# Ordering repairs in the hand-synchronised four-chunk Mamba/FFN pipeline: Vector-engine reuse of scan buffers, the sync queue's load order, and the spacers after register-valued waits

A Trainium2 kernel in raw Bass, reviewed for correctness before it was run.

## The reference

~~~python
import numpy as np
import jax
import jax.numpy as jnp
def _softmax(x, axis=-1):
    return jax.nn.softmax(x, axis=axis)
def _gelu(x):
    return jax.nn.gelu(x, approximate=True)
def _silu(x):
    return jax.nn.silu(x)
def _sigmoid(x):
    return jax.nn.sigmoid(x)
def _layernorm(x, axis=-1, eps=1e-05):
    m = jnp.mean(x, axis=axis, keepdims=True)
    v = jnp.var(x, axis=axis, keepdims=True)
    return (x - m) / jnp.sqrt(v + eps)
def _scatter_add(tgt, idx, src, axis=0):
    return tgt.at[idx].add(src)
def _segment_sum(src, seg, n):
    return jax.ops.segment_sum(src, seg, n)
kernel_name = 'mk_recurrent_d1_jaxref_r4_74767a'
def setup_inputs(seed: int=0):
    np.random.seed(seed)
    _w = jnp.asarray
    def _L0_attn_setup():
        import jax, jax.numpy as jnp
        import numpy as np
        H = 1024
        D_IN = 2048
        N = 16
        K = 4
        R = 64
        EPS = 1e-06
        def rms_forward(x, eps=EPS):
            xf = x.astype(jnp.float32)
            var = jnp.mean(xf * xf, axis=-1, keepdims=True)
            return (xf * jax.lax.rsqrt(var + eps)).astype(x.dtype)
        key = jax.random.key(seed)
        ks = jax.random.split(key, 10)
        s = 0.02
        hidden_states = jax.random.normal(ks[0], (2, 256, H), dtype=jnp.float32)
        W_in = jax.random.normal(ks[1], (2 * D_IN, H), dtype=jnp.float32) * s
        conv_w = jax.random.normal(ks[2], (D_IN, K), dtype=jnp.float32) * 0.2
        conv_b = jax.random.normal(ks[3], (D_IN,), dtype=jnp.float32) * 0.02
        W_x = jax.random.normal(ks[4], (R + 2 * N, D_IN), dtype=jnp.float32) * s
        W_dt = jax.random.normal(ks[5], (D_IN, R), dtype=jnp.float32) * s
        b_dt = jax.random.normal(ks[6], (D_IN,), dtype=jnp.float32) * 0.02
        A_log = jnp.log(jnp.broadcast_to(jnp.arange(1, N + 1, dtype=jnp.float32)[None, :], (D_IN, N)))
        D = jnp.ones((D_IN,), dtype=jnp.float32)
        W_out = jax.random.normal(ks[7], (H, D_IN), dtype=jnp.float32) * s
        return {'hidden_states': hidden_states, 'W_in': W_in, 'conv_w': conv_w, 'conv_b': conv_b, 'W_x': W_x, 'W_dt': W_dt, 'b_dt': b_dt, 'A_log': A_log, 'D': D, 'W_out': W_out}
    _L0_attn_in = _L0_attn_setup()
    def _L0_ffn_setup():
        import jax, jax.numpy as jnp
        import numpy as np
        NUM_EXPERTS = 8
        RANK = 32
        ALPHA = 16.0
        TOP_K = 2
        TEMPERATURE = 1.0
        GAMMA = 0.5
        SOFT_TOPK_TEMP = 0.5
        N_GRAM = 2
        EPS = 1e-06
        key = jax.random.key(seed)
        ks = jax.random.split(key, 6)
        d_in, d_out = (1024, 1024)
        Bsz, T = (4, 512)
        x = jax.random.normal(ks[0], (Bsz, T, d_in), dtype=jnp.float32)
        W = jax.random.normal(ks[1], (d_out, d_in), dtype=jnp.float32) / np.sqrt(d_in)
        b = jax.random.normal(ks[2], (d_out,), dtype=jnp.float32) * 0.01
        A = jax.random.normal(ks[3], (d_in, RANK), dtype=jnp.float32) / np.sqrt(d_in)
        Bmat = jax.random.normal(ks[4], (RANK, d_out), dtype=jnp.float32) * 0.01
        LiMEs = jax.random.normal(ks[5], (NUM_EXPERTS, RANK), dtype=jnp.float32) * 0.1
        return {'x': x, 'W': W, 'b': b, 'A': A, 'Bmat': Bmat, 'LiMEs': LiMEs}
    _L0_ffn_in = _L0_ffn_setup()
    _d = {'L0_attn_hidden_states': _L0_attn_in['hidden_states'], 'L0_attn_W_in': _L0_attn_in['W_in'], 'L0_attn_conv_w': _L0_attn_in['conv_w'], 'L0_attn_conv_b': _L0_attn_in['conv_b'], 'L0_attn_W_x': _L0_attn_in['W_x'], 'L0_attn_W_dt': _L0_attn_in['W_dt'], 'L0_attn_b_dt': _L0_attn_in['b_dt'], 'L0_attn_A_log': _L0_attn_in['A_log'], 'L0_attn_D': _L0_attn_in['D'], 'L0_attn_W_out': _L0_attn_in['W_out'], 'L0_ffn_W': _L0_ffn_in['W'], 'L0_ffn_b': _L0_ffn_in['b'], 'L0_ffn_A': _L0_ffn_in['A'], 'L0_ffn_Bmat': _L0_ffn_in['Bmat'], 'L0_ffn_LiMEs': _L0_ffn_in['LiMEs']}
    _x0 = _d['L0_attn_hidden_states']
    _d['L0_attn_hidden_states'] = jax.random.normal(jax.random.fold_in(jax.random.key(seed), 1), (2, 1024, 1024), dtype=_x0.dtype)
    del _x0
    return _d
def reference(L0_attn_hidden_states, L0_attn_W_in, L0_attn_conv_w, L0_attn_conv_b, L0_attn_W_x, L0_attn_W_dt, L0_attn_b_dt, L0_attn_A_log, L0_attn_D, L0_attn_W_out, L0_ffn_W, L0_ffn_b, L0_ffn_A, L0_ffn_Bmat, L0_ffn_LiMEs):
    def _L0_attn_ref(hidden_states, W_in, conv_w, conv_b, W_x, W_dt, b_dt, A_log, D, W_out):
        import jax, jax.numpy as jnp
        import numpy as np
        H = 1024
        D_IN = 2048
        N = 16
        K = 4
        R = 64
        EPS = 1e-06
        def rms_forward(x, eps=EPS):
            xf = x.astype(jnp.float32)
            var = jnp.mean(xf * xf, axis=-1, keepdims=True)
            return (xf * jax.lax.rsqrt(var + eps)).astype(x.dtype)
        b, L, _ = hidden_states.shape
        proj = hidden_states @ W_in.T
        x, gate = (proj[..., :D_IN], proj[..., D_IN:])
        xpad = jnp.pad(x, ((0, 0), (K - 1, 0), (0, 0)))
        xc = conv_b
        for j in range(K):
            xc = xc + conv_w[:, j] * xpad[:, j:j + L, :]
        x = jax.nn.silu(xc)
        ssm = x @ W_x.T
        ts, Bm, Cm = (ssm[..., :R], ssm[..., R:R + N], ssm[..., R + N:])
        ts = rms_forward(ts)
        Bm = rms_forward(Bm)
        Cm = rms_forward(Cm)
        dt = jax.nn.softplus(ts @ W_dt.T + b_dt)
        A = -jnp.exp(A_log.astype(jnp.float32))
        def step(state, inp):
            dt_t, B_t, C_t, u_t = inp
            dA = jnp.exp(dt_t[..., None] * A)
            state = state * dA + (dt_t * u_t)[..., None] * B_t[:, None, :]
            y = jnp.einsum('bdn,bn->bd', state, C_t)
            return (state, y)
        init = jnp.zeros((b, D_IN, N), dtype=jnp.float32)
        xs = (dt.transpose(1, 0, 2), Bm.transpose(1, 0, 2), Cm.transpose(1, 0, 2), x.transpose(1, 0, 2))
        _, ys = jax.lax.scan(step, init, xs)
        y = ys.transpose(1, 0, 2) + x * D
        y = y * jax.nn.silu(gate)
        return y @ W_out.T
    def _L0_ffn_ref(x, W, b, A, Bmat, LiMEs):
        import jax, jax.numpy as jnp
        import numpy as np
        NUM_EXPERTS = 8
        RANK = 32
        ALPHA = 16.0
        TOP_K = 2
        TEMPERATURE = 1.0
        GAMMA = 0.5
        SOFT_TOPK_TEMP = 0.5
        N_GRAM = 2
        EPS = 1e-06
        Bsz, T, d_in = x.shape
        E = LiMEs.shape[0]
        scaling = ALPHA / RANK
        H = jnp.einsum('btd,od->bto', x, W) + b
        z = jnp.einsum('btd,dr->btr', x, A)
        anchors = jnp.arange(N_GRAM - 1, T, N_GRAM)
        H_slice = H[:, anchors, :E]
        delta_slice = jnp.einsum('bar,er->bae', z[:, anchors], LiMEs)
        H_scale = jnp.maximum(jnp.max(jnp.abs(H_slice)), EPS)
        d_scale = jnp.maximum(jnp.max(jnp.abs(delta_slice)), EPS)
        logits = ((1.0 - GAMMA) * (H_slice / H_scale) + GAMMA * (delta_slice / d_scale)) / TEMPERATURE
        probs = jax.nn.softmax(logits, axis=-1)
        topk_vals, _ = jax.lax.top_k(probs, TOP_K)
        thresh = topk_vals[..., -1:]
        mask = jax.nn.sigmoid((probs - thresh) / SOFT_TOPK_TEMP)
        weights = probs * mask
        weights = weights / (jnp.sum(weights, axis=-1, keepdims=True) + 1e-09)
        weights_full = jnp.repeat(weights, N_GRAM, axis=1)
        p_mix = jnp.einsum('bte,er->btr', weights_full, LiMEs)
        delta = jnp.einsum('btr,ro->bto', z * p_mix, Bmat) * scaling
        return H + delta
    x = L0_attn_hidden_states
    xn = _layernorm(x, axis=-1)
    s = _L0_attn_ref(xn, L0_attn_W_in, L0_attn_conv_w, L0_attn_conv_b, L0_attn_W_x, L0_attn_W_dt, L0_attn_b_dt, L0_attn_A_log, L0_attn_D, L0_attn_W_out)
    g = _silu(_L0_ffn_ref(xn, L0_ffn_W, L0_ffn_b, L0_ffn_A, L0_ffn_Bmat, L0_ffn_LiMEs))
    x = x + s * g
    return x
_drawn_inputs = setup_inputs
def setup_inputs(seed=0):
    import zlib
    import numpy as np
    out = dict(_drawn_inputs(seed))
    spreads = {'L0_attn_D': (1.0, 0.6)}
    factors = {'L0_attn_conv_b': 4.031,
     'L0_attn_W_dt': 3.319,
     'L0_attn_b_dt': 25.058,
     'L0_ffn_b': 45.732,
     'L0_ffn_A': 8.0,
     'L0_ffn_Bmat': 8.0,
     'L0_ffn_LiMEs': 8.0}
    for name, (base, spread) in spreads.items():
        noise = np.random.default_rng([zlib.crc32(name.encode()), seed]).standard_normal(out[name].shape)
        drawn = base * np.exp(spread * noise) if base else spread * noise
        out[name] = jnp.asarray(drawn.astype(out[name].dtype))
    for name, factor in factors.items():
        out[name] = (out[name] * factor).astype(out[name].dtype)
    return out
~~~

## The kernel before

This version failed with a data race:

~~~text
RaceCondition: Single-core race (core 0)
WRITE(hb) without proper synchronization with prior op READ(hb) which is DVE instruction #267, but this WRITE is only synchronized with DVE instructions through #265.
Prior Instruction I-4314 : DVE TensorTensor wait:S[pool_p]>=1 out=[dt.float32@yacc_set:[[512, 128], [1, 512]]] in=[dt.float32@hb_set:[[2048, 128], [1, 512]], dt.float32@hb_set+512:[[2048, 128], [1, 512]]] op=AluOpType.add  update:S[dve_seq]++1
Current Instruction I-4315 : DVE TensorTensor out=[dt.float32@hb_set:[[2048, 128], [1, 1024]]] in=[dt.float32@dtu_set:[[512, 128], [0, 2], [1, 512]], dt.float32@bb_set+2048:[[8192, 128], [1, 1024]]] op=AluOpType.mult  update:S[dve_seq]++1
~~~

~~~python
from contextlib import ExitStack
import concourse.bass as bass
from concourse import mybir
F32 = mybir.dt.float32
ALU = mybir.AluOpType
ACT = mybir.ActivationFunctionType
AX = mybir.AxisListType
P = 128
BATCH, L, H = 2, 1024, 1024
D_IN, N, K_CONV, R = 2048, 16, 4, 64
E, RANK = 8, 32
TOK = BATCH * L
T = 512
NC = TOK // T
HALVES = L // T
KH = H // P
MT = D_IN // P
OT = H // P
SS = R + 2 * N
TT = TOK // P
NA = P // 2
U = 2
NU = N // U
PAIRS = MT // 2
WX = KH * P
WXX = WX + SS
WXW = WXX + K_CONV + 1
SP_A, SP_B, SP_D, SP_W = 0, N, N + 1, N + 2
SPW = SP_W + P
FW = KH * P + P + 1
HALO = K_CONV - 1
class Seq:
    def __init__(self, eng, sem):
        self.eng, self.sem, self.base, self.turn, self.n = eng, sem, 0, 0, 0
    def start(self, per, turn):
        self.per, self.turn, self.n = per, turn, 0
    def end(self, turns):
        assert self.n == self.per, (self.n, self.per)
        self.base += self.per * turns
    def did(self, ins):
        ins.then_inc(self.sem, 1)
        self.n += 1
    def wait(self):
        self.eng.wait_ge(self.sem, self.turn * self.per + (self.base + self.n))
def build(nc, x, xt, w_in, w_s, w_g, w_o, w_f, w8, a_r, lime, lime_t, b8, ident, blk, out):
    ctx = ExitStack()
    with ctx:
        sb = lambda name, shape: ctx.enter_context(nc.sbuf_tensor(name, shape, F32))
        sem = lambda name: ctx.enter_context(nc.semaphore(name))
        dram = lambda name, shape: nc.dram_tensor(name, shape, F32, kind="Internal").ap()
        xn_d = dram("xn_d", (TT, P, KH, P))
        zp_d = dram("zp_d", (NC, RANK, T))
        u_d = dram("u_d", (NC, MT, P, T))
        sg_d = dram("sg_d", (NC, MT, P, T))
        g_d = dram("g_d", (NC, OT, P, T))
        y_d = dram("y_d", (NC, MT, P, T))
        bc_d = dram("bc_d", (NC, 2, N * T))
        idt = sb("idt", [P, P])
        blkt = sb("blkt", [SS, SS])
        eps = sb("eps", [P, 3])
        bb = sb("bb", [P, N, T])
        cb = sb("cb", [P, N, T])
        hb = sb("hb", [P, 2, U, T])
        da = sb("da", [P, 2, U, T])
        yb = sb("yb", [P, MT, T])
        xn = sb("xn", [P, KH, T])
        zp = sb("zp", [RANK, T])
        wx = sb("wx", [P, 2, WXW])
        wg = sb("wg", [P, 2, WX])
        wf = sb("wf", [P, FW])
        wo = sb("wo", [P, MT * P])
        ws = sb("ws", [P, 2, SPW])
        xraw = sb("xraw", [P, T + HALO])
        tails = sb("tails", [P, MT, HALO])
        xc = sb("xc", [P, T])
        uo = sb("uo", [P, 2, T])
        sgo = sb("sgo", [P, T])
        fo = sb("fo", [P, T])
        ui = sb("ui", [P, 2, T])
        sgi = sb("sgi", [P, 2, T])
        rl = sb("rl", [P, T])
        lg = sb("lg", [P, T])
        ndt = sb("ndt", [P, T])
        dtu = sb("dtu", [P, T])
        aex = sb("aex", [P, 2, N])
        st = sb("st", [P, N])
        states = sb("states", [P, MT, N])
        yacc = sb("yacc", [P, T])
        yo = sb("yo", [P, T])
        xo = sb("xo", [P, T])
        go = sb("go", [P, T])
        ssr = sb("ssr", [SS, T])
        ssn = sb("ssn", [SS, T])
        ps = [ctx.enter_context(nc.psum_tensor(f"ps{k}", [P, T], F32)) for k in range(8)]
        p_x, p_g, p_dt, p_ss, p_o, p_f, p_ms, _ = ps
        flat = lambda t: t[:].rearrange("p a b -> p (a b)")
        lnx = [bb[:, 2 * j:2 * j + 2, :].rearrange("p a b -> p (a b)") for j in range(2)]
        lnn = [bb[:, 4 + 2 * j:6 + 2 * j, :].rearrange("p a b -> p (a b)") for j in range(2)]
        lnt = [bb[:, 8 + 2 * j:10 + 2 * j, :].rearrange("p a b -> p (a b)").rearrange("p (k t) -> p k t", k=KH) for j in range(2)]
        z_t = cb[0:RANK, 0:TOK // T, :].rearrange("p a b -> p (a b)")
        w8t = cb[:, 4, 0:KH * E].rearrange("p (k e) -> p k e", k=KH)
        art = cb[:, 5, 0:KH * RANK].rearrange("p (k e) -> p k e", k=KH)
        limet = cb[0:E, 6, 0:RANK]
        limett = cb[0:RANK, 6, RANK:RANK + E]
        b8t = cb[0:NA, 7, 0:E]
        w_t = cb[0:E, 8:10, :].rearrange("p a b -> p (a b)")
        rt = lambda k: cb[0:NA, 10 + k // 4, (k % 4) * TT * E:(k % 4 + 1) * TT * E].rearrange("p (a b) -> p a b", a=TT)
        small = cb[:, 14, :]
        st6 = small[:, 0:24].rearrange("p (j a b) -> p j a b", j=2, a=2)
        mv = small[:, 24:28].rearrange("p (j a) -> p j a", j=2)
        std = small[:, 28:32]
        gmx = small[0:NA, 40:48]
        r16 = lambda k: small[0:NA, 64 + 16 * k:80 + 16 * k]
        s_const, s_eps = sem("s_const"), sem("s_eps")
        ln_in = [sem("ln_in0"), sem("ln_in1")]
        ln_var, ln_std, ln_norm = sem("ln_var"), sem("ln_std"), sem("ln_norm")
        ln_tr, ln_tc, ln_zh = sem("ln_tr"), sem("ln_tc"), sem("ln_zh")
        ln_z, ln_h, ln_st = sem("ln_z"), sem("ln_h"), sem("ln_st")
        r_pe, r_act, r_dve, r_pool, r_zp = sem("r_pe"), sem("r_act"), sem("r_dve"), sem("r_pool"), sem("r_zp")
        ld_x = [sem("ld_x0"), sem("ld_x1")]
        ld_g = [sem("ld_g0"), sem("ld_g1")]
        ld_s = [sem("ld_s0"), sem("ld_s1")]
        ld_f, ld_o, ld_xn, ld_y, ld_b, ld_c = (sem(n) for n in ("ld_f", "ld_o", "ld_xn", "ld_y", "ld_b", "ld_c"))
        st_u, st_sg, st_g, st_y, st_o, st_bc = (sem(n) for n in ("st_u", "st_sg", "st_g", "st_y", "st_o", "st_bc"))
        pe_x, act_x, dve_conv, act_u, pe_ss = (sem(n) for n in ("pe_x", "act_x", "dve_conv", "act_u", "pe_ss"))
        pe_g, act_sg, pe_f, act_f = (sem(n) for n in ("pe_g", "act_sg", "pe_f", "act_f"))
        act_ss, pe_ms, act_rms, dve_ssn = (sem(n) for n in ("act_ss", "pe_ms", "act_rms", "dve_ssn"))
        pe_dt, act_sp, dve_dt, act_da, dve_h, pool_p, dve_y = (
            sem(n) for n in ("pe_dt", "act_sp", "dve_dt", "act_da", "dve_h", "pool_p", "dve_y"))
        pe_o, dve_o = sem("pe_o"), sem("dve_o")
        act_seq, dve_seq = sem("act_seq"), sem("dve_seq")
        block = ctx.enter_context(nc.Block())
        def slots():
            for s in range(NC + 2):
                chunk = lambda c: c if 0 <= c < NC else None
                yield chunk(s), chunk(s - 1), chunk(s - 2)
        def pairs(eng, body):
            body(0, True, False, 1)
            with eng.Fori(1, PAIRS - 1) as i:
                body(i, False, False, PAIRS - 2)
            body(PAIRS - 1, False, True, 1)
        @block.sync
        def _(sp):
            def wait(s, count):
                sp.wait_ge(s, count)
                if not isinstance(count, int):
                    sp.wait_ge(s_eps, 1)
            for dst, src in ((idt[:], ident), (blkt[:], blk), (w8t, w8), (art, a_r), (limet, lime),
                             (limett, lime_t), (b8t, b8)):
                sp.dma_start(dst, src).then_inc(s_const, 16)
            def ln_load(t, j, pair):
                sp.dma_start(lnx[j], x[t]).then_inc(ln_in[j], 16)
            ln_load(0, 0, 0)
            ln_load(1, 1, 0)
            with sp.Fori(0, TT // 2) as i:
                for j in range(2):
                    t = i * 2 + j
                    wait(ln_norm, t + 1)
                    wait(ln_tc, t + 1)
                    sp.dma_start(xn_d[t], lnt[j]).then_inc(ln_st, 16)
                    nxt = t + 2
                    sp.dma_start(lnx[j], x[nxt]).then_inc(ln_in[j], 16)
            wait(ln_in[0], 16 * (TT // 2 + 1))
            wait(ln_in[1], 16 * (TT // 2 + 1))
            wait(ln_st, 16 * TT)
            wait(r_zp, 1)
            for c in range(NC):
                sp.dma_start(zp_d[c], z_t[:, c * T:(c + 1) * T]).then_inc(ln_st, 16)
            wait(ln_st, 16 * (TT + NC))
            def load_x(c, m, j, gx):
                sp.dma_start(wx[:, j, :], w_in[m]).then_inc(ld_x[j], 16)
                sp.dma_start(wg[:, j, :], w_g[m]).then_inc(ld_g[j], 16)
            def load_s(c, m, j):
                sp.dma_start(ws[:, j, :], w_s[m]).then_inc(ld_s[j], 16)
                sp.dma_start(ui[:, j, :], u_d[c, m]).then_inc(ld_s[j], 16)
                sp.dma_start(sgi[:, j, :], sg_d[c, m]).then_inc(ld_s[j], 16)
            for cx, cs, co in slots():
                if cx is not None:
                    if cx > 0:
                        wait(pe_g, MT * cx)
                        wait(pe_f, OT * cx)
                        wait(pe_ss, MT * cx)
                        wait(dve_conv, MT * cx)
                        wait(act_f, OT * cx)
                    load_x(cx, 0, 0, MT * cx)
                    sp.dma_start(wf[:], w_f[0]).then_inc(ld_f, 16)
                    for r in range(T // P):
                        sp.dma_start(xn[:, :, r * P:(r + 1) * P], xn_d[cx * (T // P) + r]).then_inc(ld_xn, 16)
                    sp.dma_start(zp[:], zp_d[cx]).then_inc(ld_xn, 16)
                if cs is not None:
                    wait(st_u, 16 * MT * (cs + 1))
                    wait(st_sg, 16 * MT * (cs + 1))
                    if cs > 0:
                        wait(dve_y, MT * cs)
                    load_s(cs, 0, 0)
                    wait(dve_ssn, cs + 1)
                    sp.dma_start(bc_d[cs].rearrange("a (n t) -> (a n) t", n=N), ssn[R:SS, :]).then_inc(st_bc, 16)
                    wait(st_bc, 16 * (cs + 1))
                    if cs > 0:
                        wait(pool_p, NU * MT * cs)
                    for h4 in range(2):
                        w = N * T // 2
                        sp.dma_start(flat(bb)[:, h4 * w:(h4 + 1) * w],
                                     bc_d[cs, 0:1, h4 * w:(h4 + 1) * w].partition_broadcast(P)).then_inc(ld_b, 16)
                        sp.dma_start(flat(cb)[:, h4 * w:(h4 + 1) * w],
                                     bc_d[cs, 1:2, h4 * w:(h4 + 1) * w].partition_broadcast(P)).then_inc(ld_c, 16)
                if co is not None:
                    wait(st_y, 16 * MT * (co + 1))
                    wait(st_g, 16 * OT * (co + 1))
                    if co > 0:
                        wait(pe_o, OT * co)
                    sp.dma_start(yb[:], y_d[co].rearrange("m p t -> p m t")).then_inc(ld_y, 16)
                def body(i, first, last, turns, cx=cx, cs=cs, co=co):
                    for j in range(2):
                        m = i * 2 + j
                        if not (last and j == 1):
                            nj = 1 - j
                            if cx is not None:
                                gx = m + MT * cx
                                if cx > 0 or not (first and j == 0):
                                    wait(pe_ss, gx)
                                    wait(pe_g, gx)
                                    wait(dve_conv, gx)
                                load_x(cx, m + 1, nj, gx + 1)
                            if cs is not None:
                                gs = m + MT * cs
                                if cs > 0 or not (first and j == 0):
                                    wait(dve_y, gs)
                                load_s(cs, m + 1, nj)
                        if cx is not None:
                            gx = m + MT * cx
                            wait(act_u, gx + 1)
                            sp.dma_start(u_d[cx, m], uo[:, j, :]).then_inc(st_u, 16)
                            wait(act_sg, gx + 1)
                            sp.dma_start(sg_d[cx, m], sgo[:]).then_inc(st_sg, 16)
                            if j == 0:
                                gf = i + OT * cx
                                wait(act_f, gf + 1)
                                sp.dma_start(g_d[cx, i], fo[:]).then_inc(st_g, 16)
                                if not last:
                                    sp.dma_start(wf[:], w_f[i + 1]).then_inc(ld_f, 16)
                        if co is not None:
                            go_n = i + OT * co
                            if j == 0:
                                if co > 0 or not first:
                                    wait(pe_o, go_n)
                                    wait(dve_o, go_n)
                                    wait(st_o, 16 * go_n)
                                sp.dma_start(wo[:], w_o[i]).then_inc(ld_o, 16)
                                sp.dma_start(xo[:], xt[co, i]).then_inc(ld_o, 16)
                                sp.dma_start(go[:], g_d[co, i]).then_inc(ld_o, 16)
                            else:
                                wait(dve_o, go_n + 1)
                                sp.dma_start(out[co, i], xo[:]).then_inc(st_o, 16)
                        if cs is not None:
                            gs = m + MT * cs
                            wait(dve_y, gs + 1)
                            sp.dma_start(y_d[cs, m], yo[:]).then_inc(st_y, 16)
                pairs(sp, body)
            sp.wait_ge(st_o, 16 * OT * NC)
        @block.tensor
        def _(pe):
            mm = nc.tensor.matmul
            pe.wait_ge(s_const, 16 * 7)
            with pe.Fori(0, TT // 2) as i:
                for j in range(2):
                    t = i * 2 + j
                    pe.wait_ge(ln_norm, t + 1)
                    for k in range(KH):
                        ins = nc.tensor.transpose(ps[2 * j + k // 4][:, (k % 4) * P:(k % 4 + 1) * P],
                                                  lnn[j][:, k * P:(k + 1) * P], idt[:])
                    ins.then_inc(ln_tr, 1)
                    pe.wait_ge(ln_tc, t + 1)
                    pe.wait_ge(ln_z, t)
                    pe.wait_ge(ln_h, t)
                    for k in range(KH):
                        mm(ps[4][0:RANK, 0:P], art[:, k, :], lnt[j][:, k, :], start=(k == 0), stop=(k == KH - 1))
                    for k in range(KH):
                        ins = mm(ps[5][0:NA, 0:E], lnt[j][:, k, 1:P:2], w8t[:, k, :], start=(k == 0), stop=(k == KH - 1))
                    ins.then_inc(ln_zh, 1)
            pe.wait_ge(ln_z, TT)
            for t in range(TT):
                ins = mm(ps[6][0:NA, t * E:(t + 1) * E], z_t[:, t * P + 1:(t + 1) * P:2], limett, start=True, stop=True)
            ins.then_inc(r_pe, 1)
            pe.wait_ge(r_dve, 10)
            for t in range(TT):
                ins = nc.tensor.transpose(ps[t // 8][0:E, (t % 8) * NA:(t % 8 + 1) * NA], rt(5)[:, t, :], idt[0:NA, 0:NA])
            ins.then_inc(r_pe, 1)
            pe.wait_ge(r_act, 4)
            for h in range(2):
                ins = mm(ps[2 + h][0:RANK, :], limet, w_t[:, h * T:(h + 1) * T], start=True, stop=True)
            ins.then_inc(r_pe, 1)
            for cx, cs, co in slots():
                if cx is not None:
                    pe.wait_ge(ld_xn, 16 * (T // P + 1) * (cx + 1))
                if cx == 0:
                    pe.wait_ge(r_zp, 1)
                def dt_product(i, j, cs=cs):
                    gs = i * 2 + (j + MT * cs)
                    pe.wait_ge(ld_s[j], (i + PAIRS * cs + 1) * 48)
                    if not (cs == 0 and isinstance(i, int) and i == 0 and j == 0):
                        pe.wait_ge(act_sp, gs)
                    mm(p_dt[:], ws[0:R, j, SP_W:SPW], ssn[0:R, :], start=True, stop=True).then_inc(pe_dt, 1)
                if cs is not None:
                    pe.wait_ge(dve_ssn, cs + 1)
                    dt_product(0, 0)
                if co is not None:
                    pe.wait_ge(ld_y, 16 * (co + 1))
                def body(i, first, last, turns, cx=cx, cs=cs, co=co):
                    for j in range(2):
                        if cs is not None and not (last and j == 1):
                            dt_product(i + (1 if j == 1 else 0), 1 - j)
                        if cx is not None:
                            gx = i * 2 + (j + MT * cx)
                            pair = i + PAIRS * cx
                            start = cx == 0 and first and j == 0
                            pe.wait_ge(ld_x[j], (pair + 1) * 16)
                            if not start:
                                pe.wait_ge(act_x, gx)
                            for k in range(KH):
                                ins = mm(p_x[:], wx[:, j, k * P:(k + 1) * P], xn[:, k, :], start=(k == 0), stop=(k == KH - 1))
                            ins.then_inc(pe_x, 1)
                            if not (first and j == 0):
                                pe.wait_ge(act_u, gx)
                                if first and j == 1 and cx > 0:
                                    pe.wait_ge(act_ss, cx)
                                mm(p_ss[0:SS, :], wx[:, 1 - j, WX:WXX], uo[:, 1 - j, :],
                                   start=(first and j == 1), stop=False).then_inc(pe_ss, 1)
                            pe.wait_ge(ld_g[j], (pair + 1) * 16)
                            if not start:
                                pe.wait_ge(act_sg, gx)
                            for k in range(KH):
                                ins = mm(p_g[:], wg[:, j, k * P:(k + 1) * P], xn[:, k, :], start=(k == 0), stop=(k == KH - 1))
                            ins.then_inc(pe_g, 1)
                            if j == 0:
                                gf = i + OT * cx
                                pe.wait_ge(ld_f, (gf + 1) * 16)
                                if not start:
                                    pe.wait_ge(act_f, gf)
                                for k in range(KH):
                                    mm(p_f[:], wf[:, k * P:(k + 1) * P], xn[:, k, :], start=(k == 0), stop=False)
                                mm(p_f[:], wf[0:RANK, KH * P:KH * P + P], zp[:], start=False, stop=True).then_inc(pe_f, 1)
                        if co is not None and j == 1:
                            go_n = i + OT * co
                            pe.wait_ge(ld_o, (go_n + 1) * 48)
                            if not (co == 0 and first):
                                pe.wait_ge(dve_o, go_n)
                            for k in range(MT):
                                ins = mm(p_o[:], wo[:, k * P:(k + 1) * P], yb[:, k, :], start=(k == 0), stop=(k == MT - 1))
                            ins.then_inc(pe_o, 1)
                pairs(pe, body)
                if cx is not None:
                    pe.wait_ge(act_u, MT * (cx + 1))
                    mm(p_ss[0:SS, :], wx[:, 1, WX:WXX], uo[:, 1, :], start=False, stop=True).then_inc(pe_ss, 1)
                    pe.wait_ge(act_ss, cx + 1)
                    mm(p_ms[0:SS, :], blkt[:], ssn[:], start=True, stop=True).then_inc(pe_ms, 1)
        @block.scalar
        def _(act):
            seq = Seq(act, act_seq)
            f = nc.scalar.activation
            act.wait_ge(s_eps, 1)
            with act.Fori(0, TT // 2) as i:
                for j in range(2):
                    t = i * 2 + j
                    act.wait_ge(ln_var, t + 1)
                    f(std[:, j:j + 1], mv[:, j, 1:2], ACT.Sqrt, bias=eps[:, 0:1]).then_inc(ln_std, 1)
                    act.wait_ge(ln_tr, t + 1)
                    act.wait_ge(ln_st, t * 16)
                    for h in range(2):
                        ins = nc.scalar.copy(lnt[j][:, 4 * h:4 * h + 4, :], ps[2 * j + h][:].rearrange("p (a b) -> p a b", a=4))
                    ins.then_inc(ln_tc, 1)
                    act.wait_ge(ln_zh, t + 1)
                    nc.scalar.copy(z_t[:, bass.ds(t * P, P)], ps[4][0:RANK, 0:P]).then_inc(ln_z, 1)
            act.wait_ge(r_dve, 1)
            f(rt(2), rt(0), ACT.Abs).then_inc(r_act, 1)
            f(rt(3), rt(1), ACT.Abs).then_inc(r_act, 1)
            act.wait_ge(r_dve, 4)
            f(rt(2), rt(3), ACT.Exp).then_inc(r_act, 1)
            act.wait_ge(r_dve, 7)
            f(rt(3), rt(0), ACT.Exp, scale=-2.0).then_inc(r_dve, 1)
            act.wait_ge(r_pe, 2)
            for h in range(2):
                ins = nc.scalar.copy(w_t[:, h * T:(h + 1) * T], ps[h][0:E, :])
            ins.then_inc(r_act, 1)
            for cx, cs, co in slots():
                def softplus(i, j, cs=cs):
                    gs = i * 2 + (j + MT * cs)
                    act.wait_ge(pe_dt, gs + 1)
                    act.wait_ge(ld_s[j], (i + PAIRS * cs + 1) * 48)
                    if not (cs == 0 and isinstance(i, int) and i == 0 and j == 0):
                        act.wait_ge(dve_dt, gs)
                    b = ws[:, j, SP_B:SP_B + 1]
                    f(rl[:], p_dt[:], ACT.Relu, bias=b)
                    seq.did(f(lg[:], p_dt[:], ACT.Abs, bias=b))
                    seq.wait()
                    seq.did(f(lg[:], lg[:], ACT.Exp, scale=-1.0))
                    f(aex[:, j, :], ws[:, j, SP_A:SP_A + N], ACT.Exp)
                    seq.wait()
                    f(lg[:], lg[:], ACT.Ln, bias=eps[:, 2:3]).then_inc(act_sp, 1)
                if cs is not None:
                    seq.start(2, 0)
                    softplus(0, 0)
                    seq.end(1)
                def body(i, first, last, turns, cx=cx, cs=cs, co=co):
                    seq.start(0 if cs is None else 2 * (1 if last else 2), i - 1 if turns > 1 else 0)
                    for j in range(2):
                        if cs is not None:
                            gs = i * 2 + (j + MT * cs)
                            for q in range(NU):
                                if q == 0:
                                    act.wait_ge(dve_dt, gs + 1)
                                    act.wait_ge(act_sp, gs + 1)
                                if q == 2 and not (last and j == 1):
                                    softplus(i + (1 if j == 1 else 0), 1 - j)
                                if not (cs == 0 and first and j == 0 and q < 2):
                                    act.wait_ge(dve_h, gs * NU + (q - 1))
                                for n in range(U):
                                    ins = f(da[:, q % 2, n, :], ndt[:], ACT.Exp, scale=aex[:, j, q * U + n:q * U + n + 1])
                                ins.then_inc(act_da, 1)
                        if cx is not None:
                            gx = i * 2 + (j + MT * cx)
                            start = cx == 0 and first and j == 0
                            act.wait_ge(pe_x, gx + 1)
                            if not start:
                                act.wait_ge(dve_conv, gx)
                            nc.scalar.copy(xraw[:, HALO:], p_x[:]).then_inc(act_x, 1)
                            act.wait_ge(dve_conv, gx + 1)
                            if not (cx == 0 and first):
                                act.wait_ge(pe_ss, gx - 1)
                                act.wait_ge(st_u, (gx - 1) * 16)
                            f(uo[:, j, :], xc[:], ACT.Silu).then_inc(act_u, 1)
                            act.wait_ge(pe_g, gx + 1)
                            if not start:
                                act.wait_ge(st_sg, gx * 16)
                            f(sgo[:], p_g[:], ACT.Silu).then_inc(act_sg, 1)
                            if j == 0:
                                gf = i + OT * cx
                                act.wait_ge(pe_f, gf + 1)
                                if not start:
                                    act.wait_ge(st_g, gf * 16)
                                f(fo[:], p_f[:], ACT.Silu, bias=wf[:, FW - 1:FW]).then_inc(act_f, 1)
                    seq.end(turns)
                pairs(act, body)
                if cx is not None:
                    act.wait_ge(pe_ss, MT * (cx + 1))
                    if cs is not None:
                        act.wait_ge(pe_dt, MT * (cs + 1))
                        act.wait_ge(st_bc, 16 * (cs + 1))
                    nc.scalar.copy(ssr[:], p_ss[0:SS, :])
                    f(ssn[:], p_ss[0:SS, :], ACT.Square).then_inc(act_ss, 1)
                    act.wait_ge(pe_ms, cx + 1)
                    f(ssn[:], p_ms[0:SS, :], ACT.Sqrt, bias=eps[0:SS, 1:2]).then_inc(act_rms, 1)
        @block.vector
        def _(dve):
            v = nc.vector
            seq = Seq(dve, dve_seq)
            v.memset(eps[:, 0:1], 1e-5)
            v.memset(eps[:, 1:2], 1e-6)
            v.memset(eps[:, 2:3], 1.0).then_inc(s_eps, 1)
            dve.wait_ge(s_const, 16 * 7)
            with dve.Fori(0, TT // 2) as i:
                seq.start(6, i)
                for j in range(2):
                    t = i * 2 + j
                    dve.wait_ge(ln_in[j], (i + 1) * 16)
                    for h in range(2):
                        ins = v.bn_stats(st6[:, j, h, :], lnx[j][:, h * 512:(h + 1) * 512])
                    seq.did(ins)
                    seq.wait()
                    dve.wait_ge(s_const, 16 * 7)
                    v.bn_aggr(mv[:, j, :], st6[:, j, :, :].rearrange("p a b -> p (a b)")).then_inc(ln_var, 1)
                    dve.wait_ge(ln_std, t + 1)
                    seq.did(v.reciprocal(std[:, 2 + j:3 + j], std[:, j:j + 1]))
                    seq.wait()
                    v.tensor_scalar(lnn[j], lnx[j], mv[:, j, 0:1], std[:, 2 + j:3 + j], ALU.subtract, ALU.mult).then_inc(ln_norm, 1)
                    dve.wait_ge(ln_zh, t + 1)
                    v.tensor_tensor(rt(0)[:, bass.ds(t, 1), :].rearrange("p a b -> p (a b)"), ps[5][0:NA, 0:E], b8t, ALU.add).then_inc(ln_h, 1)
                    seq.did(v.tensor_copy(gmx[:, 7:8], b8t[:, 0:1]))
                seq.end(TT // 2)
            n_r = [0]
            def did(ins):
                ins.then_inc(r_dve, 1)
                n_r[0] += 1
                dve.wait_ge(r_dve, n_r[0])
            bc = lambda a: a.rearrange("p (a b) -> p a b", b=1).broadcast_to([NA, TT, E])
            dve.wait_ge(r_pe, 1)
            dve.wait_ge(ln_h, TT)
            did(v.tensor_copy(rt(1), ps[6][0:NA, 0:TT * E].rearrange("p (a b) -> p a b", a=TT)))
            dve.wait_ge(r_act, 2)
            v.tensor_reduce(gmx[:, 0:1], rt(2), AX.XY, ALU.max)
            did(v.tensor_reduce(gmx[:, 1:2], rt(3), AX.XY, ALU.max))
            dve.wait_ge(r_pool, 1)
            seq.start(17, 0)
            step = lambda ins: (seq.did(ins), seq.wait())
            step(v.tensor_scalar(gmx[:, 4:6], gmx[:, 2:4], 1e-6, None, ALU.max))
            step(v.reciprocal(gmx[:, 0:2], gmx[:, 4:6]))
            step(v.tensor_scalar(gmx[:, 2:4], gmx[:, 0:2], 0.5, None, ALU.mult))
            step(v.tensor_scalar(rt(0), rt(0), gmx[:, 2:3], None, ALU.mult))
            step(v.tensor_scalar(rt(1), rt(1), gmx[:, 3:4], None, ALU.mult))
            did(v.tensor_tensor(rt(3), rt(1), rt(0), ALU.add))
            step(v.tensor_reduce(r16(0), rt(3), AX.X, ALU.max))
            did(v.tensor_tensor(rt(3), rt(3), bc(r16(0)), ALU.subtract))
            dve.wait_ge(r_act, 3)
            did(v.tensor_reduce(r16(1), rt(2), AX.X, ALU.add))
            step(v.reciprocal(r16(2), r16(1)))
            did(v.tensor_tensor(rt(1), rt(2), bc(r16(2)), ALU.mult))
            for t in range(TT):
                ins = v.max(rt(4)[:, t, :], rt(1)[:, t, :])
            step(ins)
            did(v.tensor_tensor(rt(0), rt(1), rt(4)[:, :, 1:2].broadcast_to([NA, TT, E]), ALU.subtract))
            dve.wait_ge(r_dve, 8)
            step(v.tensor_scalar(rt(3), rt(3), 1.0, None, ALU.add))
            step(v.reciprocal(rt(2), rt(3)))
            step(v.tensor_tensor(rt(0), rt(1), rt(2), ALU.mult))
            step(v.tensor_reduce(r16(3), rt(0), AX.X, ALU.add))
            step(v.tensor_scalar(r16(4), r16(3), 1e-9, None, ALU.add))
            step(v.reciprocal(r16(5), r16(4)))
            step(v.tensor_tensor(rt(5), rt(0), bc(r16(5)), ALU.mult))
            step(v.tensor_copy(gmx[:, 6:7], gmx[:, 4:5]))
            step(v.tensor_copy(gmx[:, 6:7], gmx[:, 4:5]))
            seq.end(1)
            v.tensor_copy(gmx[:, 6:7], gmx[:, 4:5]).then_inc(r_dve, 2)
            dve.wait_ge(r_pe, 3)
            for h in range(2):
                zv = z_t[:, h * L:(h + 1) * L].rearrange("p (a b) -> p a b", b=2)
                pm = ps[2 + h][0:RANK, :].rearrange("p (a b) -> p a b", b=1).broadcast_to([RANK, T, 2])
                ins = v.scalar_tensor_tensor(zv, pm, 0.5, zv, ALU.mult, ALU.mult)
            ins.then_inc(r_zp, 1)
            for cx, cs, co in slots():
                def dt(i, j, cs=cs):
                    gs = i * 2 + (j + MT * cs)
                    dve.wait_ge(act_sp, gs + 1)
                    dve.wait_ge(ld_s[j], (i + PAIRS * cs + 1) * 48)
                    seq.did(v.scalar_tensor_tensor(ndt[:], rl[:], -1.0, lg[:], ALU.mult, ALU.subtract))
                    seq.wait()
                    v.scalar_tensor_tensor(dtu[:], ndt[:], -1.0, ui[:, j, :], ALU.mult, ALU.mult).then_inc(dve_dt, 1)
                if cs is not None:
                    seq.start(1, 0)
                    dt(0, 0)
                    seq.end(1)
                    dve.wait_ge(ld_b, 32 * (cs + 1))
                def body(i, first, last, turns, cx=cx, cs=cs, co=co):
                    carried = cs is not None and cs % HALVES > 0
                    carries = cs is not None and cs % HALVES < HALVES - 1
                    per = 0
                    if cs is not None:
                        per += 2 * (carried + NU + NU * U + 2 * NU - 1 + 1) + 2 - last
                    if cx is not None:
                        per += 2 * (1 + K_CONV)
                    if co is not None:
                        per += 1
                    seq.start(per, i - 1 if turns > 1 else 0)
                    for j in range(2):
                        m = i * 2 + j
                        if cs is not None:
                            gs = i * 2 + (j + MT * cs)
                            def add_up(q):
                                dve.wait_ge(pool_p, gs * NU + (q + 1))
                                p0, p1 = hb[:, q % 2, 0, :], hb[:, q % 2, 1, :]
                                if q == 0:
                                    seq.did(v.tensor_tensor(yacc[:], p0, p1, ALU.add))
                                    return
                                seq.did(v.tensor_tensor(p0, p0, p1, ALU.add))
                                seq.wait()
                                seq.did(v.tensor_tensor(yacc[:], yacc[:], p0, ALU.add))
                            if carried:
                                seq.did(v.tensor_scalar(st[:], states[:, bass.ds(m, 1), :].rearrange("p a b -> p (a b)"), 1.0, None, ALU.mult))
                            for q in range(NU):
                                hq = hb[:, q % 2]
                                if q == 0:
                                    dve.wait_ge(dve_dt, gs + 1)
                                w = dtu[:].rearrange("p (a t) -> p a t", a=1).broadcast_to([P, U, T])
                                seq.did(v.tensor_tensor(hq, w, bb[:, q * U:(q + 1) * U, :], ALU.mult))
                                seq.wait()
                                dve.wait_ge(act_da, gs * NU + (q + 1))
                                for n in range(U):
                                    init = st[:, q * U + n:q * U + n + 1] if carried else 0.0
                                    seq.did(v.tensor_tensor_scan(hq[:, n, :], da[:, q % 2, n, :], hq[:, n, :], init, ALU.mult, ALU.add))
                                seq.wait()
                                v.tensor_copy(st[:, q * U:(q + 1) * U], hq[:, :, T - 1:T].rearrange("p a b -> p (a b)")).then_inc(dve_h, 1)
                                if q > 0:
                                    add_up(q - 1)
                            if carries:
                                dve.wait_ge(dve_h, gs * NU + NU)
                                v.tensor_scalar(states[:, bass.ds(m, 1), :].rearrange("p a b -> p (a b)"), st[:], 1.0, None, ALU.mult)
                            if not (last and j == 1):
                                dt(i + (1 if j == 1 else 0), 1 - j)
                        if cx is not None:
                            gx = i * 2 + (j + MT * cx)
                            dve.wait_ge(act_x, gx + 1)
                            if not (cx == 0 and first and j == 0):
                                dve.wait_ge(act_u, gx)
                            dve.wait_ge(ld_x[j], (i + PAIRS * cx + 1) * 16)
                            if cx % HALVES == 0:
                                seq.did(v.memset(xraw[:, 0:HALO], 0.0))
                            else:
                                seq.did(v.tensor_scalar(xraw[:, 0:HALO], tails[:, bass.ds(m, 1), :].rearrange("p a b -> p (a b)"), 1.0, None, ALU.mult))
                            seq.wait()
                            tap = lambda k: wx[:, j, WXX + k:WXX + k + 1]
                            seq.did(v.tensor_scalar(xc[:], xraw[:, 0:T], tap(0), tap(K_CONV), ALU.mult, ALU.add))
                            for k in range(1, K_CONV):
                                seq.wait()
                                seq.did(v.scalar_tensor_tensor(xc[:], xraw[:, k:k + T], tap(k), xc[:], ALU.mult, ALU.add))
                            seq.wait()
                            v.tensor_scalar(tails[:, bass.ds(m, 1), :].rearrange("p a b -> p (a b)"), xraw[:, T:T + HALO], 1.0, None, ALU.mult).then_inc(dve_conv, 1)
                        if cs is not None:
                            add_up(NU - 1)
                            seq.wait()
                            seq.did(v.scalar_tensor_tensor(yacc[:], ui[:, j, :], ws[:, j, SP_D:SP_D + 1], yacc[:], ALU.mult, ALU.add))
                            seq.wait()
                            if not (cs == 0 and first and j == 0):
                                dve.wait_ge(st_y, gs * 16)
                            v.tensor_tensor(yo[:], yacc[:], sgi[:, j, :], ALU.mult).then_inc(dve_y, 1)
                        if co is not None and j == 1:
                            go_n = i + OT * co
                            dve.wait_ge(pe_o, go_n + 1)
                            dve.wait_ge(ld_o, (go_n + 1) * 48)
                            seq.did(v.tensor_tensor(go[:], p_o[:], go[:], ALU.mult))
                            seq.wait()
                            v.tensor_tensor(xo[:], xo[:], go[:], ALU.add).then_inc(dve_o, 1)
                    seq.end(turns)
                pairs(dve, body)
                if cx is not None:
                    dve.wait_ge(act_rms, cx + 1)
                    seq.start(1, 0)
                    seq.did(v.reciprocal(ssn[:], ssn[:]))
                    seq.wait()
                    v.tensor_tensor(ssn[:], ssn[:], ssr[:], ALU.mult).then_inc(dve_ssn, 1)
                    seq.end(1)
        @block.gpsimd
        def _(pool):
            pool.wait_ge(r_dve, 2)
            nc.gpsimd.partition_all_reduce(gmx[:, 2:4], gmx[:, 0:2], NA, bass.bass_isa.ReduceOp.max).then_inc(r_pool, 1)
            for cx, cs, co in slots():
                if cs is None:
                    continue
                pool.wait_ge(ld_c, 32 * (cs + 1))
                def body(i, first, last, turns, cs=cs):
                    for j in range(2):
                        gs = i * 2 + (j + MT * cs)
                        for q in range(NU):
                            pool.wait_ge(dve_h, gs * NU + (q + 1))
                            nc.gpsimd.tensor_tensor(hb[:, q % 2], hb[:, q % 2], cb[:, q * U:(q + 1) * U, :], ALU.mult).then_inc(pool_p, 1)
                pairs(pool, body)
_OUTS = ("out", (NC, OT, P, T))
def kernel(L0_attn_hidden_states, L0_attn_W_in, L0_attn_conv_w, L0_attn_conv_b, L0_attn_W_x, L0_attn_W_dt,
           L0_attn_b_dt, L0_attn_A_log, L0_attn_D, L0_attn_W_out, L0_ffn_W, L0_ffn_b, L0_ffn_A, L0_ffn_Bmat,
           L0_ffn_LiMEs):
    import numpy as np
    import concourse.bacc as bacc
    from concourse.bass_utils import run_bass_kernel_spmd
    def tiles(w, k):
        return w.reshape(-1, P, k, P).transpose(0, 3, 2, 1).reshape(-1, P, k * P)
    def cols(v):
        return v.reshape(-1, P, v.size // v.shape[0])
    x = L0_attn_hidden_states.reshape(TOK, H)
    f32 = x.dtype
    w_in = tiles(L0_attn_W_in, KH)
    w_dt = np.zeros((MT, P, P), f32)
    w_dt[:, :R] = L0_attn_W_dt.reshape(MT, P, R).transpose(0, 2, 1)
    b_mat = np.zeros((OT, P, P), f32)
    b_mat[:, :RANK] = L0_ffn_Bmat.reshape(RANK, OT, P).transpose(1, 0, 2)
    blk = np.zeros((SS, SS), f32)
    for a, n in ((0, R), (R, N), (R + N, N)):
        blk[a:a + n, a:a + n] = 1.0 / n
    arrays = {
        "x": np.concatenate([x.reshape(TT, P, H), x.reshape(TT, P, H)[:2]]),
        "xt": x.reshape(NC, T, OT, P).transpose(0, 2, 3, 1),
        "w_in": np.concatenate([w_in[:MT], L0_attn_W_x.T.reshape(MT, P, SS), cols(L0_attn_conv_w),
                                cols(L0_attn_conv_b)], axis=2),
        "w_s": np.concatenate([cols(L0_attn_A_log), cols(L0_attn_b_dt), cols(L0_attn_D), w_dt], axis=2),
        "w_g": w_in[MT:],
        "w_o": tiles(L0_attn_W_out, MT),
        "w_f": np.concatenate([tiles(L0_ffn_W, KH), b_mat, cols(L0_ffn_b)], axis=2),
        "w8": L0_ffn_W[:E].reshape(E, KH, P).transpose(2, 1, 0),
        "a_r": L0_ffn_A.reshape(KH, P, RANK).transpose(1, 0, 2),
        "lime": L0_ffn_LiMEs,
        "lime_t": L0_ffn_LiMEs.T,
        "b8": np.broadcast_to(L0_ffn_b[:E], (NA, E)),
        "ident": np.eye(P, dtype=f32),
        "blk": blk,
    }
    nc = bacc.Bacc("TRN2", target_bir_lowering=False, num_devices=1)
    arrays = {k: np.ascontiguousarray(v) for k, v in arrays.items()}
    args = [nc.dram_tensor(k, v.shape, F32, kind="ExternalInput").ap() for k, v in arrays.items()]
    out = nc.dram_tensor(_OUTS[0], _OUTS[1], F32, kind="ExternalOutput").ap()
    build(nc, *args, out)
    r = run_bass_kernel_spmd(nc, [arrays], core_ids=[0]).results[0]["out"]
    return r.transpose(0, 3, 1, 2).reshape(BATCH, L, H)
~~~

## The change

The kernel runs layernorm, a router, and then a slot pipeline in which one chunk is projected, the previous chunk is scanned and the one before that is projected out, all ordered by explicit semaphores. This change adds waits on `dve_seq`, `dve_y` and `dve_conv` so that the Vector engine's rewrites of `hb`, `ndt`, `dtu`, `yacc` and `xraw` come after its own earlier accesses. It moves `load_s` ahead of `load_x` on the sync queue so that the dt product of the next tile always has its operands. It also replaces the always-true waits that followed register-valued waits with increments of two dedicated counters.

~~~diff
--- before.py
+++ after.py
@@ -127,8 +127,9 @@
         act_ss, pe_ms, act_rms, dve_ssn = (sem(n) for n in ("act_ss", "pe_ms", "act_rms", "dve_ssn"))
         pe_dt, act_sp, dve_dt, act_da, dve_h, pool_p, dve_y = (
             sem(n) for n in ("pe_dt", "act_sp", "dve_dt", "act_da", "dve_h", "pool_p", "dve_y"))
         pe_o, dve_o = sem("pe_o"), sem("dve_o")
+        sp_passed, dve_passed = sem("sp_passed"), sem("dve_passed")
         act_seq, dve_seq = sem("act_seq"), sem("dve_seq")
         block = ctx.enter_context(nc.Block())
         def slots():
             for s in range(NC + 2):
@@ -143,9 +144,9 @@
         def _(sp):
             def wait(s, count):
                 sp.wait_ge(s, count)
                 if not isinstance(count, int):
-                    sp.wait_ge(s_eps, 1)
+                    sp.sem_inc(sp_passed, 1)
             for dst, src in ((idt[:], ident), (blkt[:], blk), (w8t, w8), (art, a_r), (limet, lime),
                              (limett, lime_t), (b8t, b8)):
                 sp.dma_start(dst, src).then_inc(s_const, 16)
             def ln_load(t, j, pair):
@@ -214,20 +215,20 @@
                     for j in range(2):
                         m = i * 2 + j
                         if not (last and j == 1):
                             nj = 1 - j
+                            if cs is not None:
+                                gs = m + MT * cs
+                                if cs > 0 or not (first and j == 0):
+                                    wait(dve_y, gs)
+                                load_s(cs, m + 1, nj)
                             if cx is not None:
                                 gx = m + MT * cx
                                 if cx > 0 or not (first and j == 0):
                                     wait(pe_ss, gx)
                                     wait(pe_g, gx)
                                     wait(dve_conv, gx)
                                 load_x(cx, m + 1, nj, gx + 1)
-                            if cs is not None:
-                                gs = m + MT * cs
-                                if cs > 0 or not (first and j == 0):
-                                    wait(dve_y, gs)
-                                load_s(cs, m + 1, nj)
                         if cx is not None:
                             gx = m + MT * cx
                             wait(act_u, gx + 1)
                             sp.dma_start(u_d[cx, m], uo[:, j, :]).then_inc(st_u, 16)
@@ -466,9 +467,9 @@
                     for h in range(2):
                         ins = v.bn_stats(st6[:, j, h, :], lnx[j][:, h * 512:(h + 1) * 512])
                     seq.did(ins)
                     seq.wait()
-                    dve.wait_ge(s_const, 16 * 7)
+                    dve.sem_inc(dve_passed, 1)
                     v.bn_aggr(mv[:, j, :], st6[:, j, :, :].rearrange("p a b -> p (a b)")).then_inc(ln_var, 1)
                     dve.wait_ge(ln_std, t + 1)
                     seq.did(v.reciprocal(std[:, 2 + j:3 + j], std[:, j:j + 1]))
                     seq.wait()
@@ -530,8 +531,9 @@
                 def dt(i, j, cs=cs):
                     gs = i * 2 + (j + MT * cs)
                     dve.wait_ge(act_sp, gs + 1)
                     dve.wait_ge(ld_s[j], (i + PAIRS * cs + 1) * 48)
+                    seq.wait()
                     seq.did(v.scalar_tensor_tensor(ndt[:], rl[:], -1.0, lg[:], ALU.mult, ALU.subtract))
                     seq.wait()
                     v.scalar_tensor_tensor(dtu[:], ndt[:], -1.0, ui[:, j, :], ALU.mult, ALU.mult).then_inc(dve_dt, 1)
                 if cs is not None:
@@ -557,8 +559,10 @@
                             def add_up(q):
                                 dve.wait_ge(pool_p, gs * NU + (q + 1))
                                 p0, p1 = hb[:, q % 2, 0, :], hb[:, q % 2, 1, :]
                                 if q == 0:
+                                    if not (cs == 0 and first and j == 0):
+                                        dve.wait_ge(dve_y, gs)
                                     seq.did(v.tensor_tensor(yacc[:], p0, p1, ALU.add))
                                     return
                                 seq.did(v.tensor_tensor(p0, p0, p1, ALU.add))
                                 seq.wait()
@@ -568,8 +572,10 @@
                             for q in range(NU):
                                 hq = hb[:, q % 2]
                                 if q == 0:
                                     dve.wait_ge(dve_dt, gs + 1)
+                                if q > 0:
+                                    seq.wait()
                                 w = dtu[:].rearrange("p (a t) -> p a t", a=1).broadcast_to([P, U, T])
                                 seq.did(v.tensor_tensor(hq, w, bb[:, q * U:(q + 1) * U, :], ALU.mult))
                                 seq.wait()
                                 dve.wait_ge(act_da, gs * NU + (q + 1))
@@ -590,8 +596,10 @@
                             dve.wait_ge(act_x, gx + 1)
                             if not (cx == 0 and first and j == 0):
                                 dve.wait_ge(act_u, gx)
                             dve.wait_ge(ld_x[j], (i + PAIRS * cx + 1) * 16)
+                            if not (cx == 0 and first and j == 0):
+                                dve.wait_ge(dve_conv, gx)
                             if cx % HALVES == 0:
                                 seq.did(v.memset(xraw[:, 0:HALO], 0.0))
                             else:
                                 seq.did(v.tensor_scalar(xraw[:, 0:HALO], tails[:, bass.ds(m, 1), :].rearrange("p a b -> p (a b)"), 1.0, None, ALU.mult))
~~~

## The check

The check is the build for the chip, then a run in the instruction-level simulator with its race detector on. The run must end, and the outputs must be finite and agree with the reference within bounds. The ways it can end:

A. it passes
B. a data race: two accesses to the same memory (SBUF, PSUM or DRAM) that nothing orders, a PSUM bank conflict among them
C. a semaphore race: a wait that different increments can meet, or an increment or clear that is not ordered with a wait and can change what the wait sees
D. deadlock or hang: instructions wait on each other for ever, whether the build finds the cycle, the simulator stops, or the run times out
E. NaN or inf turns up in an output or on the way
F. wrong values: finite, but they differ from the reference by more than the check allows
G. a read of memory that was never written or still holds another tile's data, or an access out of bounds
H. the build refuses the kernel: no space, an operand or instruction that the hardware rules do not allow, or a check of the builder such as low-precision accumulation
I. the chip stops the program with an error

## The review, before the run

The old report is a write-after-read inside one engine. `hb[0]` is rewritten at q=2 while DVE is only known to be past the q=1 scans, not past `add_up(0)`. The detector therefore needs a semaphore even between DVE instructions, and every reused buffer was checked on that basis.

**hb.** For q>0 the new `seq.wait()` precedes the multiply. From q=2 on it covers `add_up(q-2)`, issued at the end of iteration q-1. At q=0 the last user of half 0 is `add_up(6)` of the previous tile. It precedes that tile's `seq.wait()` before `yo`, so it is covered. Half 1 at q=1 was last used by `add_up(7)`, before the same wait. Pool's in-place product sits between `dve_h` and `pool_p`, and `add_up` waits on `pool_p`.

**yacc.** `add_up(0)` overwrites what the previous `yo` read. `dve.wait_ge(dve_y, gs)` orders this, and the skip applies only to the very first tile.

**ndt, dtu.** ACT reads of `ndt` end with `act_da >= gs*NU+8`, which the q=7 scan has waited for. DVE reads of `dtu` are covered by the new `seq.wait()` in `dt`.

**st, states, tails, xraw, xc.** `st` columns are rewritten after the `seq.wait()` that follows the scans. `states` is copied after `dve_h >= gs*NU+NU`. The `dve_conv` wait before the halo write is redundant, because `act_x` already implies it, and harmless.

**ACT self-reuse.** `aex[1-j]` is rewritten in `softplus(m+1)` after `dve_dt >= m+1`. That point follows DVE's wait for all eight `act_da` of tile m-1. `da` halves wait on `dve_h`, `lg` and `rl` on `dve_dt`, and `ssn` and `ssr` on `pe_dt` and `st_bc`.

**Loads.** `load_s(m+1)` overwrites the slot of tile m-1 after `dve_y >= gs`, which implies the PE and ACT reads of `ws`. `load_x` waits for `pe_ss`, `pe_g` and `dve_conv`. `bb` and `cb` reload after `pool_p >= 128*cs`, and Pool's last product follows DVE's last `bb` read. `yb`, `wo`, `xo`, `go` and `wf` each wait on their readers.

**Deadlock.** In the old order SP at tile m waited for `pe_ss >= gx` before issuing `load_s(m+1)`. PE reaches that `p_ss` product only after `dt_product(m+1)`, which needs that load. The new order removes the cycle. Tracing tile m, SP needs DVE(m-1). PE(m) needs ACT(m-1) and SP's load. ACT's q=2 softplus needs PE's first step in tile m. DVE's conv needs ACT's copy. `p_o` at odd tiles uses loads from the even tile. Slot starts, slot 4 without `cx` and slot 5 with only `co` also run through.

**Counts.** Waits add nothing to `Seq.n`, so the `per` assertion still holds: 2·(carried+8+16+15+1)+2−last, plus 10 for conv and 1 for output. `dve_seq` ends near 3,100. `sp_passed` collects a few hundred and `dve_passed` 16, and nothing waits on either. About 62 semaphores are used.

**Spacers.** `sem_inc` executes in queue order after the register wait, so a following DMA or `bn_aggr` stays behind it. This depends on the builder accepting the call.

**Semaphore sharing.** `act.wait_ge(st_u, (gx - 1) * 16)` can be reached while store m-1 is in flight on the same semaphore; two DMAs in flight on one semaphore are a hazard described in the Trainium skill's "DMA: Bandwidth & Descriptors". The same wait ran throughout slot 0 of the previous run without complaint. The other store waits, SP's `st_g` wait at the slot starts apart, ask for every store issued so far.

**PSUM.** Each product owns a bank. `p_ss` starts once per chunk at tile 1, after `act_ss >= cx`. No second group opens in that bank.

**Numerics.** Softplus as relu plus ln(1+exp(−|v|)), the scan, the per-batch reset by `HALVES`, block-mean RMS, router scaling, second-largest threshold, factor 0.5 and output layout all match the reference.

The `st_u` wait and the `sem_inc` spacers deserve the least trust. After them come slots 2 to 5, which the previous run never reached.

A 0.70, B 0.12, C 0.04, D 0.05, E 0.01, F 0.03, G 0.01, H 0.03, I 0.01

Forecast: A

## The result

The version passed the check.

## Why

**The reported race.** The wait `S[pool_p]>=1` in the old report fixes the prior instruction as `add_up(0)` of tile 0 in chunk 0. The current instruction reads `bb` from offset 2048, which is state 4, so it is the q=2 multiply.

DVE order in q=1 is the multiply, two scans, the `st` copy, then `add_up(0)`. The last wait before q=2 covered the second scan, two instructions before `add_up(0)`. That matches "through #265" against #267.

The new lines `if q > 0:` and `seq.wait()` ask for every `dve_seq` increment issued so far, `add_up(0)` included. The wait has to stand before the multiply. The `seq.wait()` after the multiply was already there in the failed run and did not help.

**hb across tiles.** At q=0 no new wait is added. The last user of half 0 is `add_up(6)`. `add_up(NU - 1)` and the `seq.wait()` after it come later in the same tile and cover it. Pool's in-place product is held by `dve_h` before and `pool_p` after.

**The load order.** Take slot 1, where `cx=1` and `cs=0`, at tile 1.
- Old order on SP: `wait(pe_ss, gx)` with gx = 17, then `load_s` of tile 2.
- PE: `dt_product` of tile 2, which waits for `ld_s[0]` at (1+0+1)·48 = 96, then the `p_ss` product that brings `pe_ss` from 16 to 17.

SP would wait for a product that PE reaches later, and PE would wait for a load that SP issues later. By this count the old order deadlocks. The old run stopped at tile 0 on the race, so that is not run.

In the new order the one wait inside tile 1 before `load_s` of tile 2 is `dve_y >= 1`. As far as `ld_s` goes, DVE can finish tile 0: it needs `load_s` of tiles 0 and 1, and the `pe_ss` wait in front of those asks for 16, which slot 0 has already brought. The pass shows that the new order ends.

**Counts.** Added waits leave `Seq.n` alone, and `assert self.n == self.per` was met at build. Had one of the new lines been a `seq.did` without a change to `per`, that assertion would have stopped the build.

**Other new waits.** The report's wording, "synchronized with DVE instructions through", suggests that a wait on one DVE instruction covers all earlier ones. Read that way, three added waits have older cover:
- `dve_y` before the `yacc` write follows the seq waits of q=0.
- `dve_conv` before the halo write follows the seq waits of the previous tile's conv. The old run also went through slot 0's conv without it and drew no report.
- The new `seq.wait()` in `dt` follows the wait after the q=7 multiply, the last reader of `dtu`. The wait on `dve_dt` at q=0 covers the DVE read of `ndt`.

The old run left these out but stopped in tile 0 of slot 1, before any of them had an earlier access to guard in that slot, so the runs do not settle whether any of them is needed in slots 1 to 5.

**Spacers.** `sp.sem_inc(sp_passed, 1)` and `dve.sem_inc(dve_passed, 1)` built and ran. No instruction waits on either semaphore, so they cannot release anything early. The old form, a wait already met, also got through layernorm and slot 0. Whether anything is needed there is not run.

**Numbers.** The pass shows that outputs that go through the softplus, scan, state carry, router and layout agree with the reference within the check's bounds. The size of the margin is not shown.

## On a chip

`act.wait_ge(st_u, (gx - 1) * 16)` can be reached with the store of tile m-1 in flight on the same semaphore, and the Trainium skill's page "DMA: Bandwidth & Descriptors" warns of two DMAs in flight on one semaphore. But in tile m-1 ACT has waited on `st_sg` for the `sg_d` store of tile m-2, which SP issued after the `u_d` store of that tile on the same queue, so the older store has likely finished before `uo` is overwritten. This rests on that page and the code; no chip run is shown.

## The review in hindsight

The forecast was right. Two steps decided it: placing the new `seq.wait()` after `add_up(q-2)` and before the q multiply, and seeing that PE reaches the `p_ss` product "only after `dt_product(m+1)`, which needs that load". The second went beyond the old report, whose run had stopped too early to show a deadlock.

Two entries are right but do not say that older waits already gave the cover. "DVE reads of `dtu` are covered by the new `seq.wait()` in `dt`" names a wait that does cover them, but the older `seq.wait()` right after the q=7 multiply already did. The `yacc` entry likewise rests on `dve_y`, which does order it, though by the detector's prefix wording the seq waits of q=0 and q=1 stand between the old `yo` and the new write. The review called only the `dve_conv` wait redundant, by way of `act_x`.

The deadlock paragraph argues in general tile terms. Working one trip out, `pe_ss` at 17 against `ld_s[0]` at 96, would have closed it firmly. Naming `st_u` as least trusted was a caution, and the simulator raised nothing there.

## What to carry to other kernels

When a race report names one reused buffer, check where the last wait stands against the last reader, and do not assume that program order on one engine counts. The Vector engine's own earlier read had to be waited for here. A report also hides what lies behind it, so trace the queues past the failing trip. For an in-order load queue, list each wait and check that none needs work that some engine does only after a load further down the same queue.
